# First weight matrix loaded in place of its low parts, a full-precision first layer for the first tile, a third chunk split on the tensor engine, and output tiles stored from two alternating buffers

A Trainium2 kernel in raw Bass, reviewed for correctness before it was run.

## The reference

~~~python
import numpy as np
import jax
import jax.numpy as jnp
def _softmax(x, axis=-1):
    return jax.nn.softmax(x, axis=axis)
def _gelu(x):
    return jax.nn.gelu(x, approximate=True)
def _silu(x):
    return jax.nn.silu(x)
def _sigmoid(x):
    return jax.nn.sigmoid(x)
def _layernorm(x, axis=-1, eps=1e-05):
    m = jnp.mean(x, axis=axis, keepdims=True)
    v = jnp.var(x, axis=axis, keepdims=True)
    return (x - m) / jnp.sqrt(v + eps)
def _scatter_add(tgt, idx, src, axis=0):
    return tgt.at[idx].add(src)
def _segment_sum(src, seg, n):
    return jax.ops.segment_sum(src, seg, n)
kernel_name = 'mk_rec_standalone_d1_rec_r8_857b22'
def setup_inputs(seed: int=0):
    np.random.seed(seed)
    _w = jnp.asarray
    def _rec_inputs():
        import jax
        import jax.numpy as jnp
        _rk = jax.random.key(seed)
        r_x = jnp.stack([jax.random.randint(jax.random.fold_in(jax.random.fold_in(_rk, 1), 0), (1024,), 8, 4992, jnp.int32), jax.random.randint(jax.random.fold_in(jax.random.fold_in(_rk, 1), 1), (1024,), 138, 40001, jnp.int32), jax.random.randint(jax.random.fold_in(jax.random.fold_in(_rk, 1), 2), (1024,), 9, 39986, jnp.int32), jax.random.randint(jax.random.fold_in(jax.random.fold_in(_rk, 1), 3), (1024,), 140, 39909, jnp.int32), jax.random.randint(jax.random.fold_in(jax.random.fold_in(_rk, 1), 4), (1024,), 46, 39997, jnp.int32), jax.random.randint(jax.random.fold_in(jax.random.fold_in(_rk, 1), 5), (1024,), 73, 39997, jnp.int32), jax.random.randint(jax.random.fold_in(jax.random.fold_in(_rk, 1), 6), (1024,), 49, 39958, jnp.int32), jax.random.randint(jax.random.fold_in(jax.random.fold_in(_rk, 1), 7), (1024,), 4, 39877, jnp.int32), jax.random.randint(jax.random.fold_in(jax.random.fold_in(_rk, 1), 8), (1024,), 36, 39950, jnp.int32), jax.random.randint(jax.random.fold_in(jax.random.fold_in(_rk, 1), 9), (1024,), 10, 39885, jnp.int32), jax.random.randint(jax.random.fold_in(jax.random.fold_in(_rk, 1), 10), (1024,), 24, 39999, jnp.int32), jax.random.randint(jax.random.fold_in(jax.random.fold_in(_rk, 1), 11), (1024,), 47, 39985, jnp.int32), jax.random.randint(jax.random.fold_in(jax.random.fold_in(_rk, 1), 12), (1024,), 60, 39917, jnp.int32), jax.random.randint(jax.random.fold_in(jax.random.fold_in(_rk, 1), 13), (1024,), 60, 39998, jnp.int32), jax.random.randint(jax.random.fold_in(jax.random.fold_in(_rk, 1), 14), (1024,), 14, 39940, jnp.int32), jax.random.randint(jax.random.fold_in(jax.random.fold_in(_rk, 1), 15), (1024,), 71, 39977, jnp.int32), jax.random.randint(jax.random.fold_in(jax.random.fold_in(_rk, 1), 16), (1024,), 103, 39989, jnp.int32), jax.random.randint(jax.random.fold_in(jax.random.fold_in(_rk, 1), 17), (1024,), 2, 39995, jnp.int32), jax.random.randint(jax.random.fold_in(jax.random.fold_in(_rk, 1), 18), (1024,), 94, 39954, jnp.int32), jax.random.randint(jax.random.fold_in(jax.random.fold_in(_rk, 1), 19), (1024,), 70, 39990, jnp.int32), jax.random.randint(jax.random.fold_in(jax.random.fold_in(_rk, 1), 20), (1024,), 27, 39993, jnp.int32), jax.random.randint(jax.random.fold_in(jax.random.fold_in(_rk, 1), 21), (1024,), 0, 39970, jnp.int32), jax.random.randint(jax.random.fold_in(jax.random.fold_in(_rk, 1), 22), (1024,), 94, 40001, jnp.int32), jax.random.randint(jax.random.fold_in(jax.random.fold_in(_rk, 1), 23), (1024,), 17, 39986, jnp.int32), jax.random.randint(jax.random.fold_in(jax.random.fold_in(_rk, 1), 24), (1024,), 38, 39995, jnp.int32), jax.random.randint(jax.random.fold_in(jax.random.fold_in(_rk, 1), 25), (1024,), 7, 40001, jnp.int32), jax.random.randint(jax.random.fold_in(jax.random.fold_in(_rk, 1), 26), (1024,), 18, 39962, jnp.int32), jax.random.randint(jax.random.fold_in(jax.random.fold_in(_rk, 1), 27), (1024,), 20, 39979, jnp.int32), jax.random.randint(jax.random.fold_in(jax.random.fold_in(_rk, 1), 28), (1024,), 11, 4998, jnp.int32), jax.random.randint(jax.random.fold_in(jax.random.fold_in(_rk, 1), 29), (1024,), 49, 39977, jnp.int32), jax.random.randint(jax.random.fold_in(jax.random.fold_in(_rk, 1), 30), (1024,), 3, 4991, jnp.int32), jax.random.randint(jax.random.fold_in(jax.random.fold_in(_rk, 1), 31), (1024,), 12, 39945, jnp.int32), jax.random.randint(jax.random.fold_in(jax.random.fold_in(_rk, 1), 32), (1024,), 47, 4995, jnp.int32), jax.random.randint(jax.random.fold_in(jax.random.fold_in(_rk, 1), 33), (1024,), 14, 39985, jnp.int32), jax.random.randint(jax.random.fold_in(jax.random.fold_in(_rk, 1), 34), (1024,), 165, 39881, jnp.int32), jax.random.randint(jax.random.fold_in(jax.random.fold_in(_rk, 1), 35), (1024,), 73, 39988, jnp.int32), jax.random.randint(jax.random.fold_in(jax.random.fold_in(_rk, 1), 36), (1024,), 22, 39949, jnp.int32), jax.random.randint(jax.random.fold_in(jax.random.fold_in(_rk, 1), 37), (1024,), 22, 39997, jnp.int32), jax.random.randint(jax.random.fold_in(jax.random.fold_in(_rk, 1), 38), (1024,), 15, 39877, jnp.int32), jax.random.randint(jax.random.fold_in(jax.random.fold_in(_rk, 1), 39), (1024,), 1, 39991, jnp.int32), jax.random.randint(jax.random.fold_in(jax.random.fold_in(_rk, 1), 40), (1024,), 70, 39853, jnp.int32), jax.random.randint(jax.random.fold_in(jax.random.fold_in(_rk, 1), 41), (1024,), 11, 4999, jnp.int32), jax.random.randint(jax.random.fold_in(jax.random.fold_in(_rk, 1), 42), (1024,), 164, 39998, jnp.int32), jax.random.randint(jax.random.fold_in(jax.random.fold_in(_rk, 1), 43), (1024,), 67, 39857, jnp.int32), jax.random.randint(jax.random.fold_in(jax.random.fold_in(_rk, 1), 44), (1024,), 7, 39999, jnp.int32), jax.random.randint(jax.random.fold_in(jax.random.fold_in(_rk, 1), 45), (1024,), 61, 39929, jnp.int32), jax.random.randint(jax.random.fold_in(jax.random.fold_in(_rk, 1), 46), (1024,), 0, 39986, jnp.int32), jax.random.randint(jax.random.fold_in(jax.random.fold_in(_rk, 1), 47), (1024,), 15, 4999, jnp.int32), jax.random.randint(jax.random.fold_in(jax.random.fold_in(_rk, 1), 48), (1024,), 80, 4989, jnp.int32), jax.random.randint(jax.random.fold_in(jax.random.fold_in(_rk, 1), 49), (1024,), 69, 39999, jnp.int32), jax.random.randint(jax.random.fold_in(jax.random.fold_in(_rk, 1), 50), (1024,), 113, 39998, jnp.int32), jax.random.randint(jax.random.fold_in(jax.random.fold_in(_rk, 1), 51), (1024,), 110, 39911, jnp.int32), jax.random.randint(jax.random.fold_in(jax.random.fold_in(_rk, 1), 52), (1024,), 36, 39989, jnp.int32), jax.random.randint(jax.random.fold_in(jax.random.fold_in(_rk, 1), 53), (1024,), 24, 39998, jnp.int32), jax.random.randint(jax.random.fold_in(jax.random.fold_in(_rk, 1), 54), (1024,), 25, 39946, jnp.int32), jax.random.randint(jax.random.fold_in(jax.random.fold_in(_rk, 1), 55), (1024,), 50, 40001, jnp.int32), jax.random.randint(jax.random.fold_in(jax.random.fold_in(_rk, 1), 56), (1024,), 42, 39958, jnp.int32), jax.random.randint(jax.random.fold_in(jax.random.fold_in(_rk, 1), 57), (1024,), 45, 39978, jnp.int32), jax.random.randint(jax.random.fold_in(jax.random.fold_in(_rk, 1), 58), (1024,), 49, 39983, jnp.int32), jax.random.randint(jax.random.fold_in(jax.random.fold_in(_rk, 1), 59), (1024,), 28, 39996, jnp.int32), jax.random.randint(jax.random.fold_in(jax.random.fold_in(_rk, 1), 60), (1024,), 30, 5000, jnp.int32), jax.random.randint(jax.random.fold_in(jax.random.fold_in(_rk, 1), 61), (1024,), 28, 39947, jnp.int32), jax.random.randint(jax.random.fold_in(jax.random.fold_in(_rk, 1), 62), (1024,), 24, 39973, jnp.int32), jax.random.randint(jax.random.fold_in(jax.random.fold_in(_rk, 1), 63), (1024,), 5, 39983, jnp.int32), jax.random.randint(jax.random.fold_in(jax.random.fold_in(_rk, 1), 64), (1024,), 12, 39940, jnp.int32), jax.random.randint(jax.random.fold_in(jax.random.fold_in(_rk, 1), 65), (1024,), 72, 39998, jnp.int32), jax.random.randint(jax.random.fold_in(jax.random.fold_in(_rk, 1), 66), (1024,), 10, 39991, jnp.int32), jax.random.randint(jax.random.fold_in(jax.random.fold_in(_rk, 1), 67), (1024,), 5, 4993, jnp.int32), jax.random.randint(jax.random.fold_in(jax.random.fold_in(_rk, 1), 68), (1024,), 3, 39993, jnp.int32), jax.random.randint(jax.random.fold_in(jax.random.fold_in(_rk, 1), 69), (1024,), 9, 39966, jnp.int32), jax.random.randint(jax.random.fold_in(jax.random.fold_in(_rk, 1), 70), (1024,), 35, 39986, jnp.int32), jax.random.randint(jax.random.fold_in(jax.random.fold_in(_rk, 1), 71), (1024,), 0, 39997, jnp.int32), jax.random.randint(jax.random.fold_in(jax.random.fold_in(_rk, 1), 72), (1024,), 10, 39951, jnp.int32), jax.random.randint(jax.random.fold_in(jax.random.fold_in(_rk, 1), 73), (1024,), 3, 4988, jnp.int32), jax.random.randint(jax.random.fold_in(jax.random.fold_in(_rk, 1), 74), (1024,), 13, 39857, jnp.int32), jax.random.randint(jax.random.fold_in(jax.random.fold_in(_rk, 1), 75), (1024,), 40, 39921, jnp.int32), jax.random.randint(jax.random.fold_in(jax.random.fold_in(_rk, 1), 76), (1024,), 17, 39957, jnp.int32), jax.random.randint(jax.random.fold_in(jax.random.fold_in(_rk, 1), 77), (1024,), 19, 39996, jnp.int32), jax.random.randint(jax.random.fold_in(jax.random.fold_in(_rk, 1), 78), (1024,), 32, 4996, jnp.int32), jax.random.randint(jax.random.fold_in(jax.random.fold_in(_rk, 1), 79), (1024,), 32, 39930, jnp.int32), jax.random.randint(jax.random.fold_in(jax.random.fold_in(_rk, 1), 80), (1024,), 78, 39980, jnp.int32), jax.random.randint(jax.random.fold_in(jax.random.fold_in(_rk, 1), 81), (1024,), 7, 39921, jnp.int32), jax.random.randint(jax.random.fold_in(jax.random.fold_in(_rk, 1), 82), (1024,), 39, 39957, jnp.int32), jax.random.randint(jax.random.fold_in(jax.random.fold_in(_rk, 1), 83), (1024,), 29, 39953, jnp.int32), jax.random.randint(jax.random.fold_in(jax.random.fold_in(_rk, 1), 84), (1024,), 2, 39861, jnp.int32), jax.random.randint(jax.random.fold_in(jax.random.fold_in(_rk, 1), 85), (1024,), 33, 39916, jnp.int32), jax.random.randint(jax.random.fold_in(jax.random.fold_in(_rk, 1), 86), (1024,), 76, 39910, jnp.int32), jax.random.randint(jax.random.fold_in(jax.random.fold_in(_rk, 1), 87), (1024,), 9, 39828, jnp.int32), jax.random.randint(jax.random.fold_in(jax.random.fold_in(_rk, 1), 88), (1024,), 74, 4998, jnp.int32), jax.random.randint(jax.random.fold_in(jax.random.fold_in(_rk, 1), 89), (1024,), 30, 4991, jnp.int32), jax.random.randint(jax.random.fold_in(jax.random.fold_in(_rk, 1), 90), (1024,), 82, 39965, jnp.int32), jax.random.randint(jax.random.fold_in(jax.random.fold_in(_rk, 1), 91), (1024,), 19, 39979, jnp.int32), jax.random.randint(jax.random.fold_in(jax.random.fold_in(_rk, 1), 92), (1024,), 17, 39999, jnp.int32), jax.random.randint(jax.random.fold_in(jax.random.fold_in(_rk, 1), 93), (1024,), 5, 39971, jnp.int32), jax.random.randint(jax.random.fold_in(jax.random.fold_in(_rk, 1), 94), (1024,), 39, 39930, jnp.int32), jax.random.randint(jax.random.fold_in(jax.random.fold_in(_rk, 1), 95), (1024,), 10, 40001, jnp.int32), jax.random.randint(jax.random.fold_in(jax.random.fold_in(_rk, 1), 96), (1024,), 77, 39930, jnp.int32), jax.random.randint(jax.random.fold_in(jax.random.fold_in(_rk, 1), 97), (1024,), 88, 39930, jnp.int32), jax.random.randint(jax.random.fold_in(jax.random.fold_in(_rk, 1), 98), (1024,), 0, 39969, jnp.int32), jax.random.randint(jax.random.fold_in(jax.random.fold_in(_rk, 1), 99), (1024,), 3, 39988, jnp.int32)], axis=1)
        return r_x
    r_x = _rec_inputs()
    def _L0_rec_setup():
        import jax, jax.numpy as jnp
        import numpy as np
        B, M, N, D, C = (1024, 100, 5000, 256, 625)
        key = jax.random.key(seed)
        ks = jax.random.split(key, 5)
        x = jax.random.randint(ks[0], (B, M), 0, N + 1)
        s1 = 1.0 / np.sqrt(N).astype(np.float32)
        W1 = jax.random.uniform(ks[1], (D, N), minval=-s1, maxval=s1, dtype=jnp.float32)
        b1 = jax.random.uniform(ks[2], (D,), minval=-s1, maxval=s1, dtype=jnp.float32)
        s2 = 1.0 / np.sqrt(D).astype(np.float32)
        W2 = jax.random.uniform(ks[3], (C, D), minval=-s2, maxval=s2, dtype=jnp.float32)
        b2 = jax.random.uniform(ks[4], (C,), minval=-s2, maxval=s2, dtype=jnp.float32)
        return {'x': x, 'W1': W1, 'b1': b1, 'W2': W2, 'b2': b2}
    _L0_rec_all = _L0_rec_setup()
    _L0_rec_in = {k: v for k, v in _L0_rec_all.items() if k in ('W1', 'b1', 'W2', 'b2')}
    del _L0_rec_all
    return {'r_x': r_x, 'L0_rec_W1': _L0_rec_in['W1'], 'L0_rec_b1': _L0_rec_in['b1'], 'L0_rec_W2': _L0_rec_in['W2'], 'L0_rec_b2': _L0_rec_in['b2']}
def reference(r_x, L0_rec_W1, L0_rec_b1, L0_rec_W2, L0_rec_b2):
    import jax
    import jax.numpy as jnp
    def _L0_rec_ref(x, W1, b1, W2, b2):
        import jax, jax.numpy as jnp
        import numpy as np
        B, M, N, D, C = (1024, 100, 5000, 256, 625)
        b, n = (x.shape[0], W1.shape[1])
        bipr = jnp.zeros((b, n + 1), jnp.float32)
        bipr = bipr.at[jnp.arange(b)[:, None], x].set(1.0)
        bipr = bipr[:, :-1]
        h = bipr @ W1.T + b1
        return h @ W2.T + b2
    y = _L0_rec_ref(r_x, L0_rec_W1, L0_rec_b1, L0_rec_W2, L0_rec_b2)
    return y
_drawn_inputs = setup_inputs
def setup_inputs(seed=0):
    import zlib
    import numpy as np
    out = dict(_drawn_inputs(seed))
    spreads = {}
    factors = {}
    for name, (base, spread) in spreads.items():
        noise = np.random.default_rng([zlib.crc32(name.encode()), seed]).standard_normal(out[name].shape)
        drawn = base * np.exp(spread * noise) if base else spread * noise
        out[name] = jnp.asarray(drawn.astype(out[name].dtype))
    for name, factor in factors.items():
        out[name] = (out[name] * factor).astype(out[name].dtype)
    return out
~~~

## The kernel before

This version passed the check below.

~~~python
import concourse.bass as bass
import concourse.mybir as mybir
from contextlib import ExitStack
BATCH, IDS, N_IDS, D, CLASSES = 1024, 100, 5000, 256, 625
P = 128
LO = 128
LO_BITS = 7
HI = -(-N_IDS // LO)
TILE = 128
TILES = BATCH // TILE
BANK = 512
D_HALVES = D // P
CUT = min(CLASSES, BANK)
HOT_ROWS = 32
HOT_SLOTS = 4
HOT_STEPS = TILE // HOT_ROWS
COUNT_ROWS = 16
COUNT_SLOTS = 2
COUNT_STEPS = TILE // COUNT_ROWS
ROWS_PER_BANK = COUNT_ROWS // 2
CHUNKS = 10
CHUNK_HI = HI // CHUNKS
PE_CHUNKS = [0, 1]
DVE_CHUNKS = [c for c in range(CHUNKS) if c not in PE_CHUNKS]
STAGES = 4
HI_BEFORE = [11, 20, 28, 34]
HI_BEFORE_FIRST = [2 * CHUNK_HI, 4 * CHUNK_HI, 7 * CHUNK_HI, 10 * CHUNK_HI]
assert HOT_STEPS == HOT_SLOTS and 2 * len(HI_BEFORE) == COUNT_STEPS
assert CHUNK_HI * CHUNKS == HI and CHUNK_HI * D == 2 * BANK and ROWS_PER_BANK * HI <= BANK
def recommender(nc, ids, w1, b1, w2, b2, out):
    f32, f32r, bf16, i32 = mybir.dt.float32, mybir.dt.float32r, mybir.dt.bfloat16, mybir.dt.int32
    ALU, ACT = mybir.AluOpType, mybir.ActivationFunctionType
    with ExitStack() as ctx:
        def sb(name, shape, dt):
            return ctx.enter_context(nc.sbuf_tensor(name, shape, dt))
        def sem(name):
            return ctx.enter_context(nc.semaphore(name))
        ids_i = sb("ids_i", [IDS, BATCH], i32)
        lows_i = sb("lows_i", [IDS, BATCH], i32)
        wrap = lows_i[:, :].bitcast(f32)
        lows = sb("lows", [IDS, BATCH, 2], bf16)
        highs = sb("highs", [IDS, BATCH, 2], bf16)
        digit = sb("digit", [P, LO], bf16)
        hot = sb("hot", [IDS, HOT_SLOTS, HOT_ROWS, LO + HI], bf16)
        bits = sb("bits", [P, 2, HI, TILE], f32r)
        w_stage = sb("w_stage", [P, STAGES, CHUNK_HI, D], f32)
        w_parts = sb("w_parts", [P, HI, 2, D], f32r)
        w2_s = sb("w2_s", [P, D_HALVES, CLASSES], f32)
        b1_s = sb("b1_s", [P, D_HALVES], f32)
        b2_s = sb("b2_s", [P, CLASSES], f32)
        ident = sb("ident", [P, P], f32)
        neg_ident = sb("neg_ident", [P, P], f32r)
        h_high = sb("h_high", [TILE, D], f32)
        h = sb("h", [TILE, D], f32)
        hT = sb("hT", [P, D_HALVES, TILE], f32)
        y, y_last = (w_stage[:, s].rearrange("p k d -> p (k d)")[:, 0:CLASSES] for s in (1, 0))
        counts = ctx.enter_context(nc.psum_tensor("counts", [P, COUNT_SLOTS, 2, BANK], f32))
        acc = ctx.enter_context(nc.psum_tensor("acc", [TILE, 2 * BANK], f32))
        fin = ctx.enter_context(nc.psum_tensor("fin", [P, 2 * BANK], f32))
        def diff(c):
            return acc if c == PE_CHUNKS[0] else fin
        hT_psum = [acc[:, half * BANK:half * BANK + D].rearrange("p (c b) -> p c b", c=D_HALVES)
                   for half in range(2)]
        ids_landed = [sem(f"ids_landed{n}") for n in range(3)]
        small_landed = sem("small_landed")
        w_landed = [sem(f"w_landed{s}") for s in range(STAGES)]
        const_made = sem("const_made")
        vec_chain = sem("vec_chain")
        digits_int = sem("digits_int")
        digits_ready = sem("digits_ready")
        w_high_ready = sem("w_high_ready")
        neg_ident_ready = sem("neg_ident_ready")
        w_diff = sem("w_diff")
        w_low_pe = sem("w_low_pe")
        w_low_dve = sem("w_low_dve")
        hot_ready = sem("hot_ready")
        counted = sem("counted")
        bits_ready = sem("bits_ready")
        acc_ready = sem("acc_ready")
        h_high_ready = sem("h_high_ready")
        h_ready = sem("h_ready")
        hT_in_psum = sem("hT_in_psum")
        hT_ready = sem("hT_ready")
        fin_ready = sem("fin_ready")
        y_ready = sem("y_ready")
        y_stored = sem("y_stored")
        pieces = [(0, TILE), (TILE, 2 * TILE), (2 * TILE, BATCH)]
        def turns(eng, first, last, turn, **how):
            with eng.Fori(0, (last - first + 1) // 2) as pair:
                turn(pair * 2 + first, 1, **how)
                turn(pair * 2 + first + 1, 0, **how)
        block = ctx.enter_context(nc.Block())
        @block.sync
        def _(sp):
            for c in range(CHUNKS):
                if c < len(pieces):
                    lo, hi = pieces[c]
                    sp.dma_start(ids_i[:, lo:hi], ids[:, lo:hi]).then_inc(ids_landed[c], 16)
                if c >= STAGES:
                    before = c - STAGES
                    if before in PE_CHUNKS:
                        sp.wait_ge(w_diff, PE_CHUNKS.index(before) + 1)
                    else:
                        sp.wait_ge(w_low_dve, DVE_CHUNKS.index(before) + 1)
                sp.dma_start(w_stage[:, c % STAGES], w1[:, c * CHUNK_HI:(c + 1) * CHUNK_HI, :])\
                    .then_inc(w_landed[c % STAGES], 16)
            with sp.Fori(0, TILES - 1) as t:
                sp.wait_ge(y_ready, t + 1)
                sp.dma_start(out[bass.ds(t * TILE, TILE), :], y).then_inc(y_stored, 16)
            sp.wait_ge(y_ready, TILES)
            sp.dma_start(out[(TILES - 1) * TILE:, :], y_last).then_inc(y_stored, 16)
            sp.wait_ge(y_stored, 16 * TILES)
        @block.gpsimd
        def _(pool):
            nc.gpsimd.iota(digit[:, :], pattern=[[1, LO]], base=0, channel_multiplier=0,
                           allow_small_or_imprecise_dtypes=True).then_inc(const_made, 1)
            nc.gpsimd.memset(ident[:, :], 0.0).then_inc(const_made, 1)
            pool.wait_ge(const_made, 2)
            nc.gpsimd.affine_select(out=ident[:, :], in_=ident[:, :], compare_op=ALU.not_equal, fill=1.0,
                                    base=0, pattern=[[-1, P]], channel_multiplier=1).then_inc(const_made, 1)
        @block.vector
        def _(dve):
            def cut(t, part):
                rows = bass.ds(t * TILE, TILE)
                x, low = ids_i[:, rows], lows_i[:, rows]
                if part == 0:
                    nc.vector.tensor_scalar(wrap[:, rows], x, 0.0, float(N_IDS + 1), ALU.is_lt, ALU.mult)\
                        .then_inc(vec_chain, 1)
                elif part == 1:
                    dve.wait_ge(vec_chain, 3 * t + 1)
                    nc.vector.tensor_tensor(x, x, wrap[:, rows], ALU.add).then_inc(vec_chain, 1)
                elif part == 2:
                    dve.wait_ge(vec_chain, 3 * t + 2)
                    nc.vector.tensor_scalar(low, x, LO - 1, None, ALU.bitwise_and).then_inc(vec_chain, 1)
                else:
                    dve.wait_ge(vec_chain, 3 * t + 3)
                    nc.vector.tensor_scalar(x, x, LO_BITS, None, ALU.arith_shift_right).then_inc(digits_int, 1)
            def one_hot(t, step):
                rows = bass.ds(t * TILE + step * HOT_ROWS, HOT_ROWS)
                for digits, at, n in ((lows, 0, LO), (highs, LO, HI)):
                    last = nc.vector.tensor_tensor(
                        hot[:, step, :, at:at + n].rearrange("m b (v w) -> m b v w", w=2),
                        digits[:, rows, :].unsqueeze(2).broadcast_to([IDS, HOT_ROWS, n // 2, 2]),
                        digit[0:IDS, 0:n].rearrange("m (v w) -> m v w", w=2).unsqueeze(1)
                        .broadcast_to([IDS, HOT_ROWS, n // 2, 2]), ALU.is_equal)
                last.then_inc(hot_ready, 1)
            def one_hot_again(t, step):
                dve.wait_ge(counted, (t - 1) * COUNT_STEPS + (step + 1) * (COUNT_STEPS // HOT_STEPS))
                if step == 0:
                    dve.wait_ge(digits_ready, t + 1)
                one_hot(t, step)
            def split_low(c):
                ks = slice(c * CHUNK_HI, (c + 1) * CHUNK_HI)
                dve.wait_ge(w_high_ready, c + 1)
                nc.vector.tensor_tensor(w_parts[:, ks, 1, :], w_stage[:, c % STAGES],
                                        w_parts[:, ks, 0, :].bitcast(f32), ALU.subtract)\
                    .then_inc(w_low_dve, 1)
            def add_halves(t, half, first):
                dve.wait_ge(h_high_ready, t + 1)
                if not first:
                    dve.wait_ge(hT_in_psum, t)
                nc.vector.tensor_tensor(h[:, :], acc[:, half * BANK + D:half * BANK + 2 * D], h_high[:, :], ALU.add)\
                    .then_inc(h_ready, 1)
            def finish(t, first=False, last=False):
                dve.wait_ge(fin_ready, t + 1)
                if not (first or last):
                    dve.wait_ge(y_stored, t * 16)
                nc.vector.tensor_tensor(y_last if last else y, fin[:, 0:CLASSES], b2_s[:, :], ALU.add)\
                    .then_inc(y_ready, 1)
            def turn(t, half, hots=True, cuts=True, first=False):
                for step in range(HOT_STEPS):
                    if hots and cuts:
                        if step < 3:
                            cut(t + 3, step)
                        if step == 2:
                            cut(t + 3, 3)
                    if hots:
                        one_hot_again(t + 2, step)
                    if step == 1:
                        add_halves(t, half, first)
                if hots:
                    finish(t, first)
            dve.wait_ge(ids_landed[0], 16)
            for part in range(4):
                cut(0, part)
            dve.wait_ge(const_made, 1)
            dve.wait_ge(digits_ready, 1)
            one_hot(0, 0)
            dve.wait_ge(ids_landed[1], 16)
            cut(1, 0)
            one_hot(0, 1)
            cut(1, 1)
            one_hot(0, 2)
            cut(1, 2)
            cut(1, 3)
            one_hot(0, 3)
            dve.wait_ge(ids_landed[2], 16)
            c = 0
            for step in range(HOT_STEPS):
                one_hot_again(1, step)
                if step < 3:
                    cut(2, step)
                for _ in range((2, 3, 3, 0)[step]):
                    split_low(DVE_CHUNKS[c])
                    c += 1
                if step == 2:
                    cut(2, 3)
            dve.wait_ge(small_landed, 3 * 16)
            turn(0, 0, first=True)
            turns(dve, 1, TILES - 4, turn)
            turn(TILES - 3, 1, cuts=False)
            add_halves(TILES - 2, 0, first=False)
            add_halves(TILES - 1, 1, first=False)
            finish(TILES - 2)
            finish(TILES - 1, last=True)
        @block.scalar
        def _(act):
            act.dma_start(w2_s[:, :, :], w2).then_inc(small_landed, 16)
            act.dma_start(b1_s[:, :], b1).then_inc(small_landed, 16)
            act.dma_start(b2_s[:, :], b2.broadcast_to([P, CLASSES])).then_inc(small_landed, 16)
            def widen(t):
                rows = bass.ds(t * TILE, TILE)
                act.wait_ge(digits_int, t + 1)
                for src, dst in ((lows_i, lows), (ids_i, highs)):
                    last = nc.scalar.activation(
                        dst[:, rows, :], src[:, rows].unsqueeze(2).broadcast_to([IDS, TILE, 2]), ACT.Copy)
                last.then_inc(digits_ready, 1)
            def split_high(c):
                act.wait_ge(w_landed[c % STAGES], 16 * (c // STAGES + 1))
                nc.scalar.activation(w_parts[:, c * CHUNK_HI:(c + 1) * CHUNK_HI, 0, :], w_stage[:, c % STAGES],
                                     ACT.Copy).then_inc(w_high_ready, 1)
            def take_low(c):
                act.wait_ge(w_diff, PE_CHUNKS.index(c) + 1)
                nc.scalar.activation(w_parts[:, c * CHUNK_HI:(c + 1) * CHUNK_HI, 1, :],
                                     diff(c)[:, :].rearrange("p (k d) -> p k d", d=D), ACT.Copy)\
                    .then_inc(w_low_pe, 1)
            def to_bits(t, half, step, fresh=False):
                rows = bits[:, half, :, step * COUNT_ROWS:(step + 1) * COUNT_ROWS]
                act.wait_ge(counted, t * COUNT_STEPS + step + 1)
                if step == 0 and not fresh:
                    act.wait_ge(acc_ready, t - 1)
                nc.scalar.activation(
                    rows.rearrange("p k (x b) -> p x b k", x=2),
                    counts[:, step % COUNT_SLOTS, :, 0:ROWS_PER_BANK * HI]
                    .rearrange("p x (b k) -> p x b k", k=HI), ACT.Sign).then_inc(bits_ready, 1)
            def take_high(t, half, first):
                act.wait_ge(acc_ready, t + 1)
                if not first:
                    act.wait_ge(h_ready, t)
                nc.scalar.activation(h_high[:, :], acc[:, half * BANK:half * BANK + D], ACT.Copy).then_inc(h_high_ready, 1)
            def take_hT(t, half, first=False):
                act.wait_ge(hT_in_psum, t + 1)
                if not first:
                    act.wait_ge(fin_ready, t)
                for c in range(D_HALVES):
                    last = nc.scalar.activation(hT[:, c, :], hT_psum[half][:, c, :], ACT.Identity,
                                                bias=b1_s[:, c:c + 1])
                last.then_inc(hT_ready, 1)
            def turn(t, half, bits_too=True, widen_too=True, first=False):
                take_high(t, half, first)
                for step in range(COUNT_STEPS):
                    if bits_too:
                        to_bits(t + 2, half, step)
                    if step == 1:
                        take_hT(t, half, first)
                    if bits_too and widen_too and step == 3:
                        widen(t + 3)
            act.wait_ge(const_made, 3)
            nc.scalar.activation(neg_ident[:, :], ident[:, :], ACT.Copy, scale=-1.0).then_inc(neg_ident_ready, 1)
            widen(0)
            split_high(0)
            split_high(1)
            split_high(2)
            for n in range(COUNT_STEPS // 2):
                to_bits(0, 0, 2 * n, fresh=True)
                to_bits(0, 0, 2 * n + 1, fresh=True)
                if n == 0:
                    take_low(0)
                if n == 1:
                    widen(1)
                if n == 2:
                    take_low(1)
                    split_high(3)
            split_high(4)
            split_high(5)
            for step in range(COUNT_STEPS):
                to_bits(1, 1, step, fresh=True)
                if step < 4:
                    split_high(step + 6)
                if step == 5:
                    widen(2)
            act.wait_ge(small_landed, 3 * 16)
            turn(0, 0, first=True)
            turns(act, 1, TILES - 4, turn)
            turn(TILES - 3, 1, widen_too=False)
            turn(TILES - 2, 0, bits_too=False)
            turn(TILES - 1, 1, bits_too=False)
        @block.tensor
        def _(pe):
            def count(t, step, first=False):
                if step % (HOT_ROWS // COUNT_ROWS) == 0:
                    pe.wait_ge(hot_ready, t * HOT_STEPS + step // (HOT_ROWS // COUNT_ROWS) + 1)
                if not (first and step < COUNT_SLOTS):
                    pe.wait_ge(bits_ready, t * COUNT_STEPS + step - COUNT_SLOTS + 1)
                for r in range(COUNT_ROWS):
                    row = step * COUNT_ROWS + r
                    digits = hot[:, row // HOT_ROWS, row % HOT_ROWS, :]
                    at = (r % ROWS_PER_BANK) * HI
                    last = nc.tensor.matmul(counts[:, step % COUNT_SLOTS, r // ROWS_PER_BANK, at:at + HI],
                                            digits[:, 0:LO], digits[:, LO:LO + HI], start=True, stop=True)
                last.then_inc(counted, 1)
            def first_layer(t, half, lo, hi, first=False, fresh=False):
                if lo == 0:
                    pe.wait_ge(bits_ready, (t + 1) * COUNT_STEPS)
                    if not fresh:
                        pe.wait_ge(h_ready, t - 1)
                for k in range(lo, hi):
                    if first and k % CHUNK_HI == 0:
                        c = k // CHUNK_HI
                        if c in PE_CHUNKS:
                            pe.wait_ge(w_low_pe, PE_CHUNKS.index(c) + 1)
                        else:
                            pe.wait_ge(w_low_dve, DVE_CHUNKS.index(c) + 1)
                    last = nc.tensor.matmul(acc[:, half * BANK:(half + 1) * BANK], bits[:, half, k, :],
                                            w_parts[:, k].rearrange("p x d -> p (x d)"),
                                            start=(k == 0), stop=(k == HI - 1))
                if hi == HI:
                    last.then_inc(acc_ready, 1)
            def transpose_h(t, half):
                pe.wait_ge(h_ready, t + 1)
                for c in range(D_HALVES):
                    last = nc.tensor.transpose(hT_psum[half][:, c, :], h[:, c * P:(c + 1) * P], ident[:, :])
                last.then_inc(hT_in_psum, 1)
            def second_layer(t, first=False):
                pe.wait_ge(hT_ready, t + 1)
                if not first:
                    pe.wait_ge(y_ready, t)
                for lo, hi in ((0, CUT), (CUT, CLASSES)):
                    for c in range(D_HALVES):
                        last = nc.tensor.matmul(fin[:, lo:hi], hT[:, c, :], w2_s[:, c, lo:hi],
                                                start=(c == 0), stop=(c == D_HALVES - 1))
                last.then_inc(fin_ready, 1)
            def turn(t, half, count_too=True, first=False):
                done = 0
                for n, before in enumerate(HI_BEFORE):
                    first_layer(t + 1, 1 - half, done, before, fresh=first)
                    done = before
                    if count_too:
                        count(t + 2, 2 * n)
                        count(t + 2, 2 * n + 1)
                    if n == 0:
                        transpose_h(t, half)
                    if n == 1 and count_too:
                        second_layer(t, first)
                first_layer(t + 1, 1 - half, done, HI)
                if not count_too:
                    second_layer(t)
            def subtract_high(c):
                pe.wait_ge(w_high_ready, c + 1)
                n = PE_CHUNKS.index(c)
                if n >= 2:
                    pe.wait_ge(w_low_pe, n)
                per_bank = CHUNK_HI // 2
                for bank in range(2):
                    ks = slice(bank * per_bank, (bank + 1) * per_bank)
                    to = diff(c)[:, bank * BANK:(bank + 1) * BANK]
                    nc.tensor.matmul(to, ident[:, :], w_stage[:, c % STAGES, ks].rearrange("p k d -> p (k d)"),
                                     start=True, stop=False)
                    last = nc.tensor.matmul(to, neg_ident[:, :], w_parts[:, c * CHUNK_HI:(c + 1) * CHUNK_HI, 0, :]
                                            [:, ks, :], start=False, stop=True)
                last.then_inc(w_diff, 1)
            pe.wait_ge(const_made, 3)
            pe.wait_ge(neg_ident_ready, 1)
            for n in range(COUNT_STEPS // 2):
                if n < 2:
                    subtract_high(PE_CHUNKS[n])
                count(0, 2 * n, first=True)
                count(0, 2 * n + 1, first=True)
            done = 0
            for n, before in enumerate(HI_BEFORE_FIRST):
                first_layer(0, 0, done, before, first=True, fresh=True)
                done = before
                count(1, 2 * n)
                count(1, 2 * n + 1)
            pe.wait_ge(small_landed, 3 * 16)
            turn(0, 0, first=True)
            turns(pe, 1, TILES - 4, turn)
            turn(TILES - 3, 1)
            turn(TILES - 2, 0, count_too=False)
            transpose_h(TILES - 1, 1)
            second_layer(TILES - 1)
def kernel(r_x, L0_rec_W1, L0_rec_b1, L0_rec_W2, L0_rec_b2):
    import numpy as np
    import concourse.bacc as bacc
    from concourse.bass_utils import run_bass_kernel_spmd
    w1 = np.zeros((HI * LO, D), np.float32)
    w1[:N_IDS] = np.asarray(L0_rec_W1).T
    arrays = {
        "ids": np.ascontiguousarray(np.asarray(r_x).T),
        "w1": np.ascontiguousarray(w1.reshape(HI, LO, D).transpose(1, 0, 2)),
        "b1": np.ascontiguousarray(np.asarray(L0_rec_b1).reshape(D_HALVES, P).T),
        "w2": np.ascontiguousarray(np.asarray(L0_rec_W2).T.reshape(D_HALVES, P, CLASSES).transpose(1, 0, 2)),
        "b2": np.ascontiguousarray(np.asarray(L0_rec_b2).reshape(1, CLASSES)),
    }
    nc = bacc.Bacc("TRN2", target_bir_lowering=False, num_devices=1)
    drams = [nc.dram_tensor(name, a.shape, mybir.dt.from_np(a.dtype), kind="ExternalInput").ap()
             for name, a in arrays.items()]
    out = nc.dram_tensor("out", (BATCH, CLASSES), mybir.dt.float32, kind="ExternalOutput").ap()
    recommender(nc, *drams, out)
    return run_bass_kernel_spmd(nc, [arrays], core_ids=[0]).results[0]["out"]
~~~

## The change

The start-up phase should no longer wait for the high/low split of the first weight matrix. All of `w1` is loaded at once into the bytes that later hold the low parts, with one semaphore per chunk. The first tile multiplies chunks 3 to 9 in plain fp32 straight from the loaded weights, and VectorE makes their low parts in place afterwards, during the first turn. The staging ring goes away, and the space it frees lets the output alternate between two buffers so that a store can overlap the next tile's finish.

~~~diff
--- before.py
+++ after.py
@@ -19,13 +19,13 @@
 COUNT_STEPS = TILE // COUNT_ROWS
 ROWS_PER_BANK = COUNT_ROWS // 2
 CHUNKS = 10
 CHUNK_HI = HI // CHUNKS
-PE_CHUNKS = [0, 1]
+PE_CHUNKS = [0, 1, 2]
 DVE_CHUNKS = [c for c in range(CHUNKS) if c not in PE_CHUNKS]
-STAGES = 4
+SPLITS = [[3, 4, 5], [6, 7], [8, 9], []]
+FIRST_TILE = [[0, 1], [3, 4], [5, 6], [7, 8], [9, 2]]
 HI_BEFORE = [11, 20, 28, 34]
-HI_BEFORE_FIRST = [2 * CHUNK_HI, 4 * CHUNK_HI, 7 * CHUNK_HI, 10 * CHUNK_HI]
 assert HOT_STEPS == HOT_SLOTS and 2 * len(HI_BEFORE) == COUNT_STEPS
 assert CHUNK_HI * CHUNKS == HI and CHUNK_HI * D == 2 * BANK and ROWS_PER_BANK * HI <= BANK
 def recommender(nc, ids, w1, b1, w2, b2, out):
     f32, f32r, bf16, i32 = mybir.dt.float32, mybir.dt.float32r, mybir.dt.bfloat16, mybir.dt.int32
@@ -42,9 +42,10 @@
         highs = sb("highs", [IDS, BATCH, 2], bf16)
         digit = sb("digit", [P, LO], bf16)
         hot = sb("hot", [IDS, HOT_SLOTS, HOT_ROWS, LO + HI], bf16)
         bits = sb("bits", [P, 2, HI, TILE], f32r)
-        w_stage = sb("w_stage", [P, STAGES, CHUNK_HI, D], f32)
+        with nc.sbuf_tensor("w1_place", [P, HI, 2, D], f32) as w1_place:
+            w1_s = w1_place[:, :, 1, :]
         w_parts = sb("w_parts", [P, HI, 2, D], f32r)
         w2_s = sb("w2_s", [P, D_HALVES, CLASSES], f32)
         b1_s = sb("b1_s", [P, D_HALVES], f32)
         b2_s = sb("b2_s", [P, CLASSES], f32)
@@ -52,9 +53,9 @@
         neg_ident = sb("neg_ident", [P, P], f32r)
         h_high = sb("h_high", [TILE, D], f32)
         h = sb("h", [TILE, D], f32)
         hT = sb("hT", [P, D_HALVES, TILE], f32)
-        y, y_last = (w_stage[:, s].rearrange("p k d -> p (k d)")[:, 0:CLASSES] for s in (1, 0))
+        y = sb("y", [TILE, 2, CLASSES], f32)
         counts = ctx.enter_context(nc.psum_tensor("counts", [P, COUNT_SLOTS, 2, BANK], f32))
         acc = ctx.enter_context(nc.psum_tensor("acc", [TILE, 2 * BANK], f32))
         fin = ctx.enter_context(nc.psum_tensor("fin", [P, 2 * BANK], f32))
         def diff(c):
@@ -62,9 +63,9 @@
         hT_psum = [acc[:, half * BANK:half * BANK + D].rearrange("p (c b) -> p c b", c=D_HALVES)
                    for half in range(2)]
         ids_landed = [sem(f"ids_landed{n}") for n in range(3)]
         small_landed = sem("small_landed")
-        w_landed = [sem(f"w_landed{s}") for s in range(STAGES)]
+        w_landed = [sem(f"w_landed{c}") for c in range(CHUNKS)]
         const_made = sem("const_made")
         vec_chain = sem("vec_chain")
         digits_int = sem("digits_int")
         digits_ready = sem("digits_ready")
@@ -72,8 +73,9 @@
         neg_ident_ready = sem("neg_ident_ready")
         w_diff = sem("w_diff")
         w_low_pe = sem("w_low_pe")
         w_low_dve = sem("w_low_dve")
+        w1_used = sem("w1_used")
         hot_ready = sem("hot_ready")
         counted = sem("counted")
         bits_ready = sem("bits_ready")
         acc_ready = sem("acc_ready")
@@ -95,21 +97,15 @@
             for c in range(CHUNKS):
                 if c < len(pieces):
                     lo, hi = pieces[c]
                     sp.dma_start(ids_i[:, lo:hi], ids[:, lo:hi]).then_inc(ids_landed[c], 16)
-                if c >= STAGES:
-                    before = c - STAGES
-                    if before in PE_CHUNKS:
-                        sp.wait_ge(w_diff, PE_CHUNKS.index(before) + 1)
-                    else:
-                        sp.wait_ge(w_low_dve, DVE_CHUNKS.index(before) + 1)
-                sp.dma_start(w_stage[:, c % STAGES], w1[:, c * CHUNK_HI:(c + 1) * CHUNK_HI, :])\
-                    .then_inc(w_landed[c % STAGES], 16)
-            with sp.Fori(0, TILES - 1) as t:
-                sp.wait_ge(y_ready, t + 1)
-                sp.dma_start(out[bass.ds(t * TILE, TILE), :], y).then_inc(y_stored, 16)
-            sp.wait_ge(y_ready, TILES)
-            sp.dma_start(out[(TILES - 1) * TILE:, :], y_last).then_inc(y_stored, 16)
+                ks = slice(c * CHUNK_HI, (c + 1) * CHUNK_HI)
+                sp.dma_start(w1_s[:, ks, :], w1[:, ks, :]).then_inc(w_landed[c], 16)
+            with sp.Fori(0, TILES // 2) as pair:
+                for half in range(2):
+                    t = pair * 2 + half
+                    sp.wait_ge(y_ready, t + 1)
+                    sp.dma_start(out[bass.ds(t * TILE, TILE), :], y[:, half, :]).then_inc(y_stored, 16)
             sp.wait_ge(y_stored, 16 * TILES)
         @block.gpsimd
         def _(pool):
             nc.gpsimd.iota(digit[:, :], pattern=[[1, LO]], base=0, channel_multiplier=0,
@@ -151,25 +147,28 @@
                 one_hot(t, step)
             def split_low(c):
                 ks = slice(c * CHUNK_HI, (c + 1) * CHUNK_HI)
                 dve.wait_ge(w_high_ready, c + 1)
-                nc.vector.tensor_tensor(w_parts[:, ks, 1, :], w_stage[:, c % STAGES],
+                dve.wait_ge(w1_used, DVE_CHUNKS.index(c) + 1)
+                nc.vector.tensor_tensor(w_parts[:, ks, 1, :], w1_s[:, ks, :],
                                         w_parts[:, ks, 0, :].bitcast(f32), ALU.subtract)\
                     .then_inc(w_low_dve, 1)
             def add_halves(t, half, first):
                 dve.wait_ge(h_high_ready, t + 1)
                 if not first:
                     dve.wait_ge(hT_in_psum, t)
                 nc.vector.tensor_tensor(h[:, :], acc[:, half * BANK + D:half * BANK + 2 * D], h_high[:, :], ALU.add)\
                     .then_inc(h_ready, 1)
-            def finish(t, first=False, last=False):
+            def finish(t, half, fresh=False):
                 dve.wait_ge(fin_ready, t + 1)
-                if not (first or last):
-                    dve.wait_ge(y_stored, t * 16)
-                nc.vector.tensor_tensor(y_last if last else y, fin[:, 0:CLASSES], b2_s[:, :], ALU.add)\
+                if not fresh:
+                    dve.wait_ge(y_stored, (t - 1) * 16)
+                nc.vector.tensor_tensor(y[:, half, :], fin[:, 0:CLASSES], b2_s[:, :], ALU.add)\
                     .then_inc(y_ready, 1)
-            def turn(t, half, hots=True, cuts=True, first=False):
+            def turn(t, half, hots=True, cuts=True, first=False, fresh=False):
                 for step in range(HOT_STEPS):
+                    for c in SPLITS[step] if first else []:
+                        split_low(c)
                     if hots and cuts:
                         if step < 3:
                             cut(t + 3, step)
                         if step == 2:
@@ -178,9 +177,9 @@
                         one_hot_again(t + 2, step)
                     if step == 1:
                         add_halves(t, half, first)
                 if hots:
-                    finish(t, first)
+                    finish(t, half, fresh or first)
             dve.wait_ge(ids_landed[0], 16)
             for part in range(4):
                 cut(0, part)
             dve.wait_ge(const_made, 1)
@@ -194,26 +193,22 @@
             cut(1, 2)
             cut(1, 3)
             one_hot(0, 3)
             dve.wait_ge(ids_landed[2], 16)
-            c = 0
             for step in range(HOT_STEPS):
                 one_hot_again(1, step)
                 if step < 3:
                     cut(2, step)
-                for _ in range((2, 3, 3, 0)[step]):
-                    split_low(DVE_CHUNKS[c])
-                    c += 1
                 if step == 2:
                     cut(2, 3)
             dve.wait_ge(small_landed, 3 * 16)
             turn(0, 0, first=True)
             turns(dve, 1, TILES - 4, turn)
             turn(TILES - 3, 1, cuts=False)
             add_halves(TILES - 2, 0, first=False)
             add_halves(TILES - 1, 1, first=False)
-            finish(TILES - 2)
-            finish(TILES - 1, last=True)
+            finish(TILES - 2, 0)
+            finish(TILES - 1, 1)
         @block.scalar
         def _(act):
             act.dma_start(w2_s[:, :, :], w2).then_inc(small_landed, 16)
             act.dma_start(b1_s[:, :], b1).then_inc(small_landed, 16)
@@ -225,11 +220,11 @@
                     last = nc.scalar.activation(
                         dst[:, rows, :], src[:, rows].unsqueeze(2).broadcast_to([IDS, TILE, 2]), ACT.Copy)
                 last.then_inc(digits_ready, 1)
             def split_high(c):
-                act.wait_ge(w_landed[c % STAGES], 16 * (c // STAGES + 1))
-                nc.scalar.activation(w_parts[:, c * CHUNK_HI:(c + 1) * CHUNK_HI, 0, :], w_stage[:, c % STAGES],
-                                     ACT.Copy).then_inc(w_high_ready, 1)
+                ks = slice(c * CHUNK_HI, (c + 1) * CHUNK_HI)
+                act.wait_ge(w_landed[c], 16)
+                nc.scalar.activation(w_parts[:, ks, 0, :], w1_s[:, ks, :], ACT.Copy).then_inc(w_high_ready, 1)
             def take_low(c):
                 act.wait_ge(w_diff, PE_CHUNKS.index(c) + 1)
                 nc.scalar.activation(w_parts[:, c * CHUNK_HI:(c + 1) * CHUNK_HI, 1, :],
                                      diff(c)[:, :].rearrange("p (k d) -> p k d", d=D), ACT.Copy)\
@@ -269,25 +264,23 @@
             nc.scalar.activation(neg_ident[:, :], ident[:, :], ACT.Copy, scale=-1.0).then_inc(neg_ident_ready, 1)
             widen(0)
             split_high(0)
             split_high(1)
+            to_bits(0, 0, 0, fresh=True)
+            take_low(0)
+            to_bits(0, 0, 1, fresh=True)
             split_high(2)
-            for n in range(COUNT_STEPS // 2):
-                to_bits(0, 0, 2 * n, fresh=True)
-                to_bits(0, 0, 2 * n + 1, fresh=True)
-                if n == 0:
-                    take_low(0)
-                if n == 1:
-                    widen(1)
-                if n == 2:
-                    take_low(1)
-                    split_high(3)
-            split_high(4)
-            split_high(5)
+            to_bits(0, 0, 2, fresh=True)
+            to_bits(0, 0, 3, fresh=True)
+            take_low(1)
+            widen(1)
+            for step in range(4, COUNT_STEPS):
+                to_bits(0, 0, step, fresh=True)
+            take_low(2)
             for step in range(COUNT_STEPS):
                 to_bits(1, 1, step, fresh=True)
-                if step < 4:
-                    split_high(step + 6)
+                if step < 7:
+                    split_high(step + 3)
                 if step == 5:
                     widen(2)
             act.wait_ge(small_landed, 3 * 16)
             turn(0, 0, first=True)
@@ -308,24 +301,38 @@
                     at = (r % ROWS_PER_BANK) * HI
                     last = nc.tensor.matmul(counts[:, step % COUNT_SLOTS, r // ROWS_PER_BANK, at:at + HI],
                                             digits[:, 0:LO], digits[:, LO:LO + HI], start=True, stop=True)
                 last.then_inc(counted, 1)
-            def first_layer(t, half, lo, hi, first=False, fresh=False):
-                if lo == 0:
-                    pe.wait_ge(bits_ready, (t + 1) * COUNT_STEPS)
-                    if not fresh:
-                        pe.wait_ge(h_ready, t - 1)
+            def first_layer_begins(t, fresh=False):
+                pe.wait_ge(bits_ready, (t + 1) * COUNT_STEPS)
+                if not fresh:
+                    pe.wait_ge(h_ready, t - 1)
+            def first_layer(t, half, lo, hi, split=True):
                 for k in range(lo, hi):
-                    if first and k % CHUNK_HI == 0:
-                        c = k // CHUNK_HI
-                        if c in PE_CHUNKS:
-                            pe.wait_ge(w_low_pe, PE_CHUNKS.index(c) + 1)
-                        else:
-                            pe.wait_ge(w_low_dve, DVE_CHUNKS.index(c) + 1)
+                    if not split and k % CHUNK_HI == 0 and k // CHUNK_HI in DVE_CHUNKS:
+                        pe.wait_ge(w_low_dve, DVE_CHUNKS.index(k // CHUNK_HI) + 1)
                     last = nc.tensor.matmul(acc[:, half * BANK:(half + 1) * BANK], bits[:, half, k, :],
                                             w_parts[:, k].rearrange("p x d -> p (x d)"),
                                             start=(k == 0), stop=(k == HI - 1))
                 if hi == HI:
+                    last.then_inc(acc_ready, 1)
+            def first_layer_of_first_tile(c):
+                for k in range(c * CHUNK_HI, (c + 1) * CHUNK_HI):
+                    ends = c == FIRST_TILE[-1][-1] and (k + 1) % CHUNK_HI == 0
+                    if c in PE_CHUNKS:
+                        if k % CHUNK_HI == 0:
+                            pe.wait_ge(w_low_pe, PE_CHUNKS.index(c) + 1)
+                        last = nc.tensor.matmul(acc[:, 0:BANK], bits[:, 0, k, :],
+                                                w_parts[:, k].rearrange("p x d -> p (x d)"),
+                                                start=(k == 0), stop=ends)
+                    else:
+                        if k % CHUNK_HI == 0:
+                            pe.wait_ge(w_landed[c], 16)
+                        last = nc.tensor.matmul(acc[:, 0:D], bits[:, 0, k, :].bitcast(f32), w1_s[:, k, :],
+                                                start=False, stop=False)
+                if c in DVE_CHUNKS:
+                    last.then_inc(w1_used, 1)
+                elif ends:
                     last.then_inc(acc_ready, 1)
             def transpose_h(t, half):
                 pe.wait_ge(h_ready, t + 1)
                 for c in range(D_HALVES):
@@ -341,48 +348,49 @@
                                                 start=(c == 0), stop=(c == D_HALVES - 1))
                 last.then_inc(fin_ready, 1)
             def turn(t, half, count_too=True, first=False):
                 done = 0
+                first_layer_begins(t + 1, fresh=first)
                 for n, before in enumerate(HI_BEFORE):
-                    first_layer(t + 1, 1 - half, done, before, fresh=first)
+                    first_layer(t + 1, 1 - half, done, before, split=not first)
                     done = before
                     if count_too:
                         count(t + 2, 2 * n)
                         count(t + 2, 2 * n + 1)
                     if n == 0:
                         transpose_h(t, half)
                     if n == 1 and count_too:
                         second_layer(t, first)
-                first_layer(t + 1, 1 - half, done, HI)
+                first_layer(t + 1, 1 - half, done, HI, split=not first)
                 if not count_too:
                     second_layer(t)
             def subtract_high(c):
                 pe.wait_ge(w_high_ready, c + 1)
                 n = PE_CHUNKS.index(c)
                 if n >= 2:
                     pe.wait_ge(w_low_pe, n)
-                per_bank = CHUNK_HI // 2
+                k0, per_bank = c * CHUNK_HI, CHUNK_HI // 2
                 for bank in range(2):
-                    ks = slice(bank * per_bank, (bank + 1) * per_bank)
+                    ks = slice(k0 + bank * per_bank, k0 + (bank + 1) * per_bank)
                     to = diff(c)[:, bank * BANK:(bank + 1) * BANK]
-                    nc.tensor.matmul(to, ident[:, :], w_stage[:, c % STAGES, ks].rearrange("p k d -> p (k d)"),
+                    nc.tensor.matmul(to, ident[:, :], w1_s[:, ks, :],
                                      start=True, stop=False)
-                    last = nc.tensor.matmul(to, neg_ident[:, :], w_parts[:, c * CHUNK_HI:(c + 1) * CHUNK_HI, 0, :]
-                                            [:, ks, :], start=False, stop=True)
+                    last = nc.tensor.matmul(to, neg_ident[:, :], w_parts[:, ks, 0, :], start=False, stop=True)
                 last.then_inc(w_diff, 1)
             pe.wait_ge(const_made, 3)
             pe.wait_ge(neg_ident_ready, 1)
             for n in range(COUNT_STEPS // 2):
-                if n < 2:
+                if n < len(PE_CHUNKS):
                     subtract_high(PE_CHUNKS[n])
                 count(0, 2 * n, first=True)
                 count(0, 2 * n + 1, first=True)
-            done = 0
-            for n, before in enumerate(HI_BEFORE_FIRST):
-                first_layer(0, 0, done, before, first=True, fresh=True)
-                done = before
-                count(1, 2 * n)
-                count(1, 2 * n + 1)
+            first_layer_begins(0, fresh=True)
+            for n, chunks in enumerate(FIRST_TILE):
+                for c in chunks:
+                    first_layer_of_first_tile(c)
+                if n < COUNT_STEPS // 2:
+                    count(1, 2 * n)
+                    count(1, 2 * n + 1)
             pe.wait_ge(small_landed, 3 * 16)
             turn(0, 0, first=True)
             turns(pe, 1, TILES - 4, turn)
             turn(TILES - 3, 1)
~~~

## The check

The check is the build for the chip, then a run in the instruction-level simulator with its race detector on. The run must end, and the outputs must be finite and agree with the reference within bounds. The ways it can end:

A. it passes
B. a data race: two accesses to the same memory (SBUF, PSUM or DRAM) that nothing orders, a PSUM bank conflict among them
C. a semaphore race: a wait that different increments can meet, or an increment or clear that is not ordered with a wait and can change what the wait sees
D. deadlock or hang: instructions wait on each other for ever, whether the build finds the cycle, the simulator stops, or the run times out
E. NaN or inf turns up in an output or on the way
F. wrong values: finite, but they differ from the reference by more than the check allows
G. a read of memory that was never written or still holds another tile's data, or an access out of bounds
H. the build refuses the kernel: no space, an operand or instruction that the hardware rules do not allow, or a check of the builder such as low-precision accumulation
I. the chip stops the program with an error

## The review, before the run

**Weights in place.** `w1_place` is released before `w_parts` is allocated with the same size, so `w1_s` lies on `w_parts[:, :, 1, :]`.
- The writers of a chunk's low slot are the DMA, then `take_low` or `split_low`.
- `take_low(c)` waits on `w_diff`, which comes after PE's read. PE itself waited on `w_high_ready`, so ScalarE's read is also done.
- `split_low(c)` waits on `w_high_ready >= c + 1` and on `w1_used`. PE uses chunks 3..9 in the order of `DVE_CHUNKS`, so the indices agree.
- ScalarE writes slot 0 while PE reads slot 1, and those bytes are disjoint.
- Space is about 195 KiB per partition, less than before. Safe if the allocator is a stack.

**First tile.** Chunk 0 opens the bank with `start=(k == 0)` over all 512 columns. Chunks 3..9 add fp32 products to `acc[:, 0:D]`, and chunk 2 closes the group and increments `acc_ready`. The halves still sum to the full product. Mixing fp32 and f32r in one group was already done in `subtract_high`.

**Diff banks.** Chunk 0 uses `acc`, and chunks 1 and 2 use `fin`. The third subtraction waits `w_low_pe >= 2`. Before tile 0's second layer writes `fin`, PE has waited `w_low_pe >= 3` at chunk 2. Safe.

**Deadlock.**
- `subtract_high(2)` needs `take_low(1)`, which follows `to_bits(0,0,3)`, which needs `counted >= 4`. Those counts precede it on PE.
- `split_low(5)` needs `w1_used >= 3` and `w_high_ready >= 6`. PE reaches chunk 5 after `count(1,3)`, whose hot rows VectorE made before its turn.
- In `turn(0)` PE waits on `w_low_dve` at k = 12, 16, …, 36. VectorE's splits wait on PE's first-tile work and on ScalarE's `split_high`, which follows `to_bits(1, 1, step)` and so waits on `count(1, ...)`; all of this work on PE precedes that turn. No cycle found.

**Weight semaphores.** Each `w_landed[c]` has one DMA and one value, 16. `w1_used` has one incrementing engine. Clean.

**Output buffers.** This place deserves the least trust. `finish(t)` writes `y[:, half, :]`, which store t-2 reads. The order rests on `dve.wait_ge(y_stored, (t - 1) * 16)`. The counts are right if stores complete in issue order: t = 2 waits 16, t = 6 waits 80, t = 7 waits 96, and t = 1 waits 0 on a fresh buffer.

Two stores can now be in flight on the one `y_stored`. Store t-1 is issued once `y_ready >= t`. That needs `finish(t-1)`, which waited only for `(t - 2) * 16`, that is for stores up to t-3. So nothing orders store t-1 after store t-2.

At t = 2 the wait for 16 is meant to prove that store 0 has read `y[:, 0, :]`. Store 1's increments can supply part or all of that 16. The Trainium skill's page on DMA states this case: when two DMAs share a semaphore, the later one's early engine completions can fill the count, and one queue does not give FIFO completion. It asks for one semaphore per in-flight slot.

The old code waited `t * 16` when exactly t stores had been issued, so only the full total could satisfy it. The last store used its own buffer with no wait. The ids and weight loads also keep separate semaphores. Only `y_stored` breaks that rule, and a detector that reasons over possible orders should object however early store 0 finishes in simulated time. The final wait for `16 * TILES` is a full total and is fine. A semaphore for each half would close the gap.

**If it is not caught there.** The same gap could be reported as VectorE's write racing with the store's read. If the detector takes one queue as FIFO, the kernel passes. Values should be right in either case, since a tile takes much longer than a store.

**Other small risks.** These are a builder objection to using a released tensor, and an f32r producer check that sees the aliased DMA.

A 0.20, B 0.07, C 0.65, D 0.02, E 0.01, F 0.01, G 0.01, H 0.03, I 0.00

Forecast: C.

## The result

The version failed with a semaphore race.

~~~text
SemaphoreRace: DVE (I-400) waits for semaphore $134 y_stored >= 16, which can be met by SP (I-81) (incremented it to 16) and also by SP (I-91) (incremented it to 32): on hardware the wait may pass after either.
~~~

## The repair

A later version passed the same check. Against the failing version:

~~~diff
--- before.py
+++ after.py
@@ -85,7 +85,7 @@
         hT_ready = sem("hT_ready")
         fin_ready = sem("fin_ready")
         y_ready = sem("y_ready")
-        y_stored = sem("y_stored")
+        y_stored = [sem(f"y_stored{half}") for half in range(2)]
         pieces = [(0, TILE), (TILE, 2 * TILE), (2 * TILE, BATCH)]
         def turns(eng, first, last, turn, **how):
             with eng.Fori(0, (last - first + 1) // 2) as pair:
@@ -104,8 +104,9 @@
                 for half in range(2):
                     t = pair * 2 + half
                     sp.wait_ge(y_ready, t + 1)
-                    sp.dma_start(out[bass.ds(t * TILE, TILE), :], y[:, half, :]).then_inc(y_stored, 16)
-            sp.wait_ge(y_stored, 16 * TILES)
+                    sp.dma_start(out[bass.ds(t * TILE, TILE), :], y[:, half, :]).then_inc(y_stored[half], 16)
+            for half in range(2):
+                sp.wait_ge(y_stored[half], 16 * (TILES // 2))
         @block.gpsimd
         def _(pool):
             nc.gpsimd.iota(digit[:, :], pattern=[[1, LO]], base=0, channel_multiplier=0,
@@ -161,7 +162,7 @@
             def finish(t, half, fresh=False):
                 dve.wait_ge(fin_ready, t + 1)
                 if not fresh:
-                    dve.wait_ge(y_stored, (t - 1) * 16)
+                    dve.wait_ge(y_stored[half], (t - half) * 8)
                 nc.vector.tensor_tensor(y[:, half, :], fin[:, 0:CLASSES], b2_s[:, :], ALU.add)\
                     .then_inc(y_ready, 1)
             def turn(t, half, hots=True, cuts=True, first=False, fresh=False):
@@ -202,7 +203,9 @@
                     cut(2, 3)
             dve.wait_ge(small_landed, 3 * 16)
             turn(0, 0, first=True)
-            turns(dve, 1, TILES - 4, turn)
+            turn(1, 1, fresh=True)
+            turn(2, 0)
+            turns(dve, 3, TILES - 4, turn)
             turn(TILES - 3, 1, cuts=False)
             add_halves(TILES - 2, 0, first=False)
             add_halves(TILES - 1, 1, first=False)
~~~

## Which parts matter

Each of these was run through the same check:

- only the part of the repair at lines 205 to 205 (from `turns(dve, 1, TILES - 4, turn)`) of the failing version: failed with a semaphore race, as before
- the repair without its part at lines 205 to 205 (from `turns(dve, 1, TILES - 4, turn)`) of the failing version: passed the check

## Why

The fault lies in three lines taken together. `y = sb("y", [TILE, 2, CLASSES], f32)` gives the output two slots. The store `sp.dma_start(out[bass.ds(t * TILE, TILE), :], y[:, half, :]).then_inc(y_stored, 16)` counts both slots on one semaphore. `dve.wait_ge(y_stored, (t - 1) * 16)` then waits for less than the full total.

Before `finish(t)` overwrites `y[:, half, :]`, store t-2 must have read that slot. Stores 0 to t-2 make t-1 stores, hence `(t - 1) * 16`. By then `finish(t-1)` has already incremented `y_ready` to t, so SyncE's `sp.wait_ge(y_ready, t + 1)` for store t-1 is free to pass. Up to t stores, worth `t * 16`, can have been issued, while VectorE waits for only `(t - 1) * 16`.

The message shows the first real case. The value 16 means t = 2, the second `turn` in the first trip of `turns(dve, 1, TILES - 4, turn)`. At t = 1 the wait is for 0.

1. `finish(0)` and `finish(1)` write the two slots without waiting on any store.
2. SyncE issues stores 0 and 1 in the first trip of its loop. They are the increments to 16 and to 32, which the message names I-81 and I-91.
3. `finish(2)` waits for 16 and takes that to mean store 0 is done. Nothing makes store 1 wait for store 0, so store 1 can supply the count, and the wait proves nothing about `y[:, 0, :]`.

The version before avoided this. It waited `t * 16` when at most t stores could have been issued, so only the full total could satisfy the wait. Its last tile had its own buffer.

The repair makes `y_stored` a list of two semaphores. Each store increments `y_stored[half]`, and `finish` waits `dve.wait_ge(y_stored[half], (t - half) * 8)`. That gives 16 for t = 2 and 3, 32 for t = 4 and 5, and 48 for t = 6 and 7.

Each of these is the full total issued so far on that semaphore, because the next store from the same slot waits for the `y_ready` that this `finish` raises. At t = 2 only store 0 can have touched `y_stored[0]`, since store 2 needs `y_ready >= 3`. The final waits, `16 * (TILES // 2)` = 64 on each semaphore, again ask for the full total.

This cures the fault rather than silencing the check: every passing wait now proves that the store it stands for is complete, and two stores can still overlap.

The peeling of the VectorE loop (`turn(1, 1, fresh=True)`, `turn(2, 0)`, `turns(dve, 3, TILES - 4, turn)`) has nothing to do with it. Alone, it failed with a semaphore race as before, and the repair without it passed. It drops the wait for 0 at t = 1, which is harmless, and moves t = 2 out of the loop.

The passing version keeps the weights loaded in place, the fp32 first tile and the third PE chunk, so none of these causes a failure in this check.

The message names one wait. The arithmetic applies to t = 3 through 7 as well, but no run shows those reports separately. Nor does any run show store 1 actually finishing before store 0.

## On a chip

It could do harm on a chip. The Trainium skill's page on DMA says that two DMAs in flight on one semaphore can satisfy a wait early, because the later one's first engines fill the count; VectorE could then put tile 2 into `y[:, 0, :]` while store 0 still reads it, and rows of tile 0 could come out wrong. No chip run of this kernel is shown, and store 0 would have to lag until `finish(2)` writes.

## The review in hindsight

The forecast was right in kind and in place. The deciding step compared stores issued with stores waited for: "At t = 2 the wait for 16 is meant to prove that store 0 has read `y[:, 0, :]`. Store 1's increments can supply part or all of that 16." The tool names that wait value and those two increments.

The review also noted why the old `t * 16` was sound, and the remedy it named, "A semaphore for each half would close the gap", is the part of the repair that the runs show to be sufficient.

One sentence is looser than the code. "Only `y_stored` breaks that rule" follows a rule of one semaphore per in-flight slot, yet three loads share `small_landed`. That sharing is harmless because every wait on it is for the full `3 * 16`. The sharper test, for a semaphore that DMAs increment, is whether a wait asks for less than what can already have been issued when nothing made the later DMA wait for the earlier ones, and by that test `y_stored` is indeed the one at fault.

## What to carry to other kernels

When a store buffer goes from one slot to two, recount its completion semaphore: at each wait, compare the value with everything that may already have been issued on that semaphore. If the wait asks for less and nothing made the later DMA wait for the earlier ones, the later DMA can meet it, and being issued from the same queue does not order the completions. Give each slot its own semaphore, and check that every wait on it is for the full total that can have been issued on it by then.
